# A change to a kernel

A Trainium2 kernel in Tile. Each change is traced through the code before it is run; then its result is given, and at the end why.

## The inputs

The reference program's inputs, by name, type and shape:

~~~text
x: float32 [128, 128, 2048]
itok_B_0_15: int32 [128]
itok_B_8_3872: int32 [128]
L0_cond_weights: float32 [16, 128, 128]
L1_cond_log_dt: float32 [128]
L1_cond_C: float32 [128, 64, 2]
L1_cond_log_A_real: float32 [128, 64]
L1_cond_A_imag: float32 [128, 64]
L1_cond_D: float32 [128]
~~~

## The kernel

This version passes the check below.

~~~python
import math
from contextlib import ExitStack, nullcontext
import concourse.bass as bass
import concourse.tile as tile
from concourse import mybir
from concourse.masks import make_identity
F32 = mybir.dt.float32
FR = mybir.dt.float32r
I32 = mybir.dt.int32
U8 = mybir.dt.uint8
AF = mybir.ActivationFunctionType
ALU = mybir.AluOpType
PSUM = bass.MemoryType.PSUM
DRAM = bass.MemoryType.DRAM
P = 128
NB = 128
T = 2048
SEGS = (4, 4)
NSEG = len(SEGS)
HG = 8
NPIECE = 16
NREP = 32
FILL = (4, 4)
PRIO = 200
PACE = 4
GEN1 = 5
PINS = "av"
SWAP = [k ^ 1 for k in range(32)]
NST = 64
SEG0 = [2 * P * sum(SEGS[:k]) for k in range(NSEG)]
MAGIC = 12582912.0
LOG2E = 1.4426950408889634
LN2_HI = 0.693359375
LN2_LO = -2.12194440e-4
def _inv2pi():
    v = 1.0 / (2.0 * math.pi)
    c1 = math.floor(v * 2**14) / 2**14
    c2 = math.floor((v - c1) * 2**26) / 2**26
    return c1, c2, v - c1 - c2
C1, C2, C3 = _inv2pi()
def _body(ctx, tc, x, cond, lens, w0, log_dt, cmat, log_ar, a_im, dvec, out):
    nc = tc.nc
    H = P
    const = ctx.enter_context(tc.tile_pool(name="const", bufs=1))
    dram = ctx.enter_context(tc.tile_pool(name="dram", bufs=1, space=DRAM))
    ps_y = ctx.enter_context(tc.tile_pool(name="ps_y", bufs=1, space=PSUM))
    ps_u = ctx.enter_context(tc.tile_pool(name="ps_u", bufs=2, space=PSUM))
    ps_a = ctx.enter_context(tc.tile_pool(name="ps_a", bufs=4, space=PSUM))
    xin_pool = ctx.enter_context(tc.tile_pool(name="xin", bufs=3))
    wb_pool = ctx.enter_context(tc.tile_pool(name="wb", bufs=4))
    xt_d = [dram.tile([H, P, n, P], F32, name=f"xt{s}") for s, n in enumerate(2 * m for m in SEGS)]
    kp_d = dram.tile([H, 383], F32, name="kp_d")
    rep_d = [dram.tile([NREP, HG, 383], F32, name=f"rep{g}") for g in range(H // HG)]
    tab_d = dram.tile([H // HG, P, 6, HG * 16], F32, name="tab_d")
    car_d = [dram.tile([H, P, NB], F32, name=f"car{s}") for s in range(NSEG - 1)]
    ident = const.tile([P, P], F32, name="ident")
    make_identity(nc, ident)
    lr = const.tile([P, H], F32, name="lr")
    li = const.tile([P, H], F32, name="li")
    mask = [const.tile([P, 2, m, NB], U8, name=f"mask{s}") for s, m in enumerate(SEGS)]
    gidx = const.tile([1, NB], I32, name="gidx")
    wsb = const.tile([P, 16, P], F32, name="wsb")
    def bcast(src, n):
        return bass.AP(tensor=src.tensor, offset=src.offset, ap=[[0, P], [1, n]])
    pinned = [False]
    picks = []
    def pin(ins):
        return tc.keep_in_program_order(ins) if pinned[0] else ins
    def dma(*args):
        return pin(nc.sync.dma_start(*args))
    def mm(*args, **kw):
        return pin(nc.tensor.matmul(*args, **kw))
    def tr(*args):
        return pin(nc.tensor.transpose(*args))
    def acopy(*args):
        return pina(nc.scalar.copy(*args))
    def vec(op, *args):
        return pinv(getattr(nc.vector, op)(*args))
    def pina(ins):
        return tc.keep_in_program_order(ins) if pinned[0] and "a" in PINS else ins
    def pinv(ins):
        return tc.keep_in_program_order(ins) if pinned[0] and "v" in PINS else ins
    class First:
        def __init__(self, s, pools):
            self.s, self.pools = s, pools
            self.nch = 2 * SEGS[s]
            self.bs = P // self.nch
            self.ng = NB // self.bs
            self.banks = self.nch // 4
            self.xb = 8 // self.nch
            self.n = NB * self.banks
            self.at = 0
            self.fetched = 0
            self.xi, self.wb = {}, {}
            self.stage = None
        def fetch(self):
            s, b0 = self.s, self.fetched * self.xb
            if b0 >= NB:
                return
            assert self.fetched <= (self.at // self.banks) // self.xb + 2
            self.fetched += 1
            ts = self.nch * P
            xi = xin_pool.tile([P, self.xb, ts], F32, tag="xi", name=f"xi{s}_{b0}")
            dma(xi, x[b0 : b0 + self.xb, :, SEG0[s] : SEG0[s] + ts].rearrange("b c t -> c b t"))
            for k in range(self.xb):
                b = b0 + k
                wb = wb_pool.tile([P, P], F32, tag="wb", name=f"wb{s}_{b}")
                with tc.issue_after(picks[-4].ins) if len(picks) >= 4 else nullcontext():
                    at = nc.gpsimd.value_load(gidx[0:1, b : b + 1], min_val=0, max_val=15 * P)
                    picks.append(
                        pin(nc.gpsimd.tensor_copy(wb, wsb.rearrange("p k d -> p (k d)")[:, bass.ds(at, P)]))
                    )
                self.xi[b], self.wb[b] = xi[:, k], wb
        def unit(self, ahead=2):
            b, half = divmod(self.at, self.banks)
            g, bi = divmod(b, self.bs)
            if bi == 0 and half == 0:
                self.stage = self.pools[g % len(self.pools)].tile([P, H, self.nch, self.bs], F32, tag="stage", name=f"stage{self.s}_{g}")
            while self.fetched <= b // self.xb + ahead and self.fetched * self.xb < NB:
                self.fetch()
            ps = ps_a.tile([P, 4, P], F32, tag="aux", name=f"l0_{self.s}_{b}_{half}")
            for k in range(4):
                c = half * 4 + k
                mm(ps[:, k, :], self.xi[b][:, c * P : (c + 1) * P], self.wb[b], start=True, stop=True)
            acopy(self.stage[:, :, half * 4 : half * 4 + 4, bi].rearrange("p d c -> p c d"), ps)
            self.at += 1
            if bi == self.bs - 1 and half == self.banks - 1:
                stores.extend((self.s, g, self.stage, k) for k in range(NPIECE))
    stores = []
    def store():
        if stores:
            s, g, stage, k = stores.pop(0)
            q = H // NPIECE
            hs = slice(k * q, (k + 1) * q)
            dma(
                xt_d[s][hs, :, g, :].rearrange("h t n -> t h n"),
                stage[:, hs].rearrange("p h c b -> p h (c b)"),
            )
    def prep(pool, tabp):
        v = nc.vector
        def small(name, w=NST, dt=F32, tag=None):
            return pool.tile([P, w], dt, tag=tag or name, name=name)
        nc.sync.dma_start(wsb, w0.rearrange("k c d -> c k d"))
        v.tensor_tensor(wsb, wsb, ident[:, None, :].to_broadcast([P, 16, P]), ALU.add)
        nc.sync.dma_start(gidx, cond.rearrange("(o b) -> o b", o=1))
        v.tensor_scalar(gidx, gidx, P, None, ALU.mult)
        yield
        lni = small("ci2", NB, I32)
        nc.sync.dma_start(lni, bcast(lens, NB))
        lnf = small("lnf", NB)
        v.tensor_copy(lnf, lni)
        ti = small("ti", T // P, I32)
        nc.gpsimd.iota(ti, [[P, T // P]], base=0, channel_multiplier=1)
        tf = small("tf", T // P)
        v.tensor_copy(tf, ti)
        for s in range(NSEG):
            for c in range(2 * SEGS[s]):
                k = SEG0[s] // P + c
                v.tensor_scalar(mask[s][:, c % 2, c // 2, :], lnf, tf[:, k : k + 1], None, ALU.is_gt)
        yield
        ldt = small("ldt", 1)
        nc.sync.dma_start(ldt, log_dt.rearrange("(h o) -> h o", o=1))
        cc = small("cc", 2 * NST)
        nc.sync.dma_start(cc, cmat.rearrange("h n r -> h (n r)"))
        la = small("la")
        nc.sync.dma_start(la, log_ar)
        ai = small("ai")
        nc.sync.dma_start(ai, a_im)
        def exp_parts(xv, w, tag):
            n, r, u = (pool.tile([P, 16 * NST], F32, tag="b4", bufs=6, name=f"e{k}_{tag}")[:, :w] for k in range(3))
            v.tensor_scalar(r, xv, -87.0, 88.0, ALU.max, ALU.min)
            v.tensor_scalar(n, r, LOG2E, MAGIC, ALU.mult, ALU.add)
            v.tensor_scalar(n, n, -MAGIC, None, ALU.add)
            v.scalar_tensor_tensor(r, n, -LN2_HI, r, ALU.mult, ALU.add)
            v.scalar_tensor_tensor(r, n, -LN2_LO, r, ALU.mult, ALU.add)
            v.tensor_scalar(u, r, 1.0 / 5040, None, ALU.mult)
            for k in (720, 120, 24, 6, 2):
                v.scalar_tensor_tensor(u, u, 1.0 / k, r, ALU.add, ALU.mult)
            v.scalar_tensor_tensor(r, u, 1.0, r, ALU.add, ALU.mult)
            sc = pool.tile([P, 16 * NST], I32, tag="b4", bufs=6, name=f"i_{tag}")
            v.tensor_scalar(sc[:, :w], n, 127.0, 8388608.0, ALU.add, ALU.mult)
            return r, sc[:, :w].bitcast(F32)
        def rnd(dst, src, grid=1.0):
            v.tensor_scalar(dst, src, MAGIC * grid, None, ALU.add)
            v.tensor_scalar(dst, dst, -MAGIC * grid, None, ALU.add)
        dt = small("dt", 1)
        p_, s_ = exp_parts(ldt, 1, "dt")
        v.scalar_tensor_tensor(dt, p_, 1.0, s_, ALU.add, ALU.mult)
        ea = small("ea")
        p_, s_ = exp_parts(la, NST, "la")
        v.scalar_tensor_tensor(ea, p_, 1.0, s_, ALU.add, ALU.mult)
        re = small("re")
        v.tensor_scalar(re, ea, dt[:, 0:1], -1.0, ALU.mult, ALU.mult)
        th = small("th")
        v.tensor_scalar(th, ai, dt[:, 0:1], None, ALU.mult)
        yield
        th1r = small("th1", NST, FR)
        v.tensor_copy(th1r, th)
        th1 = th1r.bitcast(F32)
        th2 = small("th2")
        v.tensor_sub(th2, th, th1)
        a0 = small("a0")
        a1 = small("a1")
        a2 = small("a2")
        fhi = small("fhi")
        flo = small("flo")
        v.tensor_scalar(a0, th1, C1, None, ALU.mult)
        rnd(a1, a0)
        v.tensor_sub(a0, a0, a1)
        v.tensor_scalar(a1, th2, C1, None, ALU.mult)
        v.scalar_tensor_tensor(a1, th1, C2, a1, ALU.mult, ALU.add)
        v.tensor_scalar(a2, th2, C2, None, ALU.mult)
        v.scalar_tensor_tensor(a2, th, C3, a2, ALU.mult, ALU.add)
        v.tensor_add(fhi, a0, a1)
        rnd(fhi, fhi, 2.0**-12)
        v.tensor_sub(a0, a0, fhi)
        v.tensor_add(a0, a0, a1)
        v.tensor_add(flo, a0, a2)
        yield
        NP9 = 9 * NST
        ang = pool.tile([P, 2, NP9], F32, tag="ang", name="ang")
        g = ang[:, 0, :]
        q = ang[:, 1, :]
        for k in range(9):
            v.tensor_scalar(g[:, k * NST : (k + 1) * NST], fhi, float(2**k), None, ALU.mult)
        rnd(q, g)
        v.tensor_sub(g, g, q)
        for k in range(9):
            gk = g[:, k * NST : (k + 1) * NST]
            v.scalar_tensor_tensor(gk, flo, float(2**k), gk, ALU.mult, ALU.add)
        rnd(q, g)
        v.tensor_sub(g, g, q)
        v.tensor_scalar(q, g, 0.25, None, ALU.add)
        tmp = pool.tile([P, 16 * NST], F32, tag="b4", bufs=6, name="tmp9")[:, :NP9]
        rnd(tmp, q)
        v.tensor_sub(q, q, tmp)
        v.tensor_scalar(ang, ang, 2.0 * math.pi, None, ALU.mult)
        v.tensor_scalar(ang, ang, -3.1415925, 3.1415925, ALU.max, ALU.min)
        yield
        sh = small("sh")
        nc.scalar.activation(sh, g[:, :NST], AF.Sin, scale=0.5)
        nc.scalar.activation(ang, ang, AF.Sin)
        sn, cs = g, q
        rem = pool.tile([P, 16 * NST], F32, tag="b4", bufs=6, name="rem")[:, :NP9]
        for k in range(9):
            v.tensor_scalar(rem[:, k * NST : (k + 1) * NST], re, float(2**k), None, ALU.mult)
        p_, s_ = exp_parts(rem, NP9, "mag")
        er = small("er")
        v.tensor_scalar(a0, s_[:, :NST], -1.0, None, ALU.add)
        v.tensor_mul(a1, p_[:, :NST], s_[:, :NST])
        v.tensor_add(a0, a0, a1)
        v.tensor_mul(a0, a0, cs[:, :NST])
        v.tensor_mul(a1, sh, sh)
        v.scalar_tensor_tensor(er, a1, -2.0, a0, ALU.mult, ALU.add)
        v.scalar_tensor_tensor(rem, p_, 1.0, s_, ALU.add, ALU.mult)
        v.tensor_mul(sn, sn, rem)
        v.tensor_mul(cs, cs, rem)
        yield
        def pw(k):
            return cs[:, k * NST : (k + 1) * NST], sn[:, k * NST : (k + 1) * NST]
        ccv = cc.rearrange("p (n r) -> p n r", r=2)
        c0, c1 = ccv[:, :, 0], ccv[:, :, 1]
        ei = pw(0)[1]
        nr, ni, csr, csi, cpr = (
            small(n, tag=t) for n, t in (("nr", "th"), ("ni", "th2"), ("csr", "flo"), ("csi", "la"), ("cpr", "re"))
        )
        cpi = small("cpi")
        v.tensor_mul(nr, c0, er)
        v.tensor_mul(a0, c1, ei)
        v.tensor_sub(nr, nr, a0)
        v.tensor_mul(ni, c0, ei)
        v.tensor_mul(a0, c1, er)
        v.tensor_add(ni, ni, a0)
        den = small("den", tag="fhi")
        v.tensor_mul(den, ea, ea)
        v.tensor_mul(a0, ai, ai)
        v.tensor_add(den, den, a0)
        v.tensor_mul(csr, ni, ai)
        v.tensor_mul(a0, nr, ea)
        v.tensor_sub(csr, csr, a0)
        v.tensor_mul(csi, ni, ea)
        v.tensor_mul(a0, nr, ai)
        v.tensor_add(csi, csi, a0)
        v.tensor_scalar(csi, csi, -1.0, None, ALU.mult)
        v.reciprocal(a1, den)
        v.tensor_mul(csr, csr, a1)
        v.tensor_mul(csi, csi, a1)
        yield
        def cmul(o_r, o_i, x_r, x_i, y_r, y_i, t):
            v.tensor_mul(o_r, x_r, y_r)
            v.tensor_mul(t, x_i, y_i)
            v.tensor_sub(o_r, o_r, t)
            v.tensor_mul(o_i, x_r, y_i)
            v.tensor_mul(t, x_i, y_r)
            v.tensor_add(o_i, o_i, t)
        l1r, l1i = pw(0)
        cmul(cpr, cpi, csr, csi, l1r, l1i, a0)
        gr, gi, hr, hi, zr, zi = (pool.tile([P, 16, NST], F32, tag="b4", bufs=6, name=f"pw{k}") for k in range(6))
        def scratch():
            return pool.tile([P, 8, NST], F32, tag="t2", name="ctmp")
        def cmul16(o, x, y):
            y = [a[:, None, :].to_broadcast([P, 8, NST]) for a in y]
            ctmp = scratch()
            for k in range(2):
                c = slice(8 * k, 8 * k + 8)
                cmul(o[0][:, c], o[1][:, c], x[0][:, c], x[1][:, c], *y, ctmp)
        def powers(o_r, o_i, k0):
            ctmp = scratch()
            v.memset(o_r[:, 0, :], 1.0)
            v.memset(o_i[:, 0, :], 0.0)
            b_r, b_i = pw(k0)
            v.tensor_copy(o_r[:, 1, :], b_r)
            v.tensor_copy(o_i[:, 1, :], b_i)
            for lev in range(1, 4):
                n = 2**lev
                b_r, b_i = (a[:, None, :].to_broadcast([P, n, NST]) for a in pw(k0 + lev))
                cmul(o_r[:, n : 2 * n, :], o_i[:, n : 2 * n, :], o_r[:, :n, :], o_i[:, :n, :],
                     b_r, b_i, ctmp[:, :n, :])
        powers(gr, gi, 0)
        yield
        powers(hr, hi, 4)
        yield
        def emit_table(idx, rows, name):
            tab = tabp.tile([P, H, 16], F32, tag="tab", name=f"tab_{name}")
            for qd in range(4):
                asm = pool.tile([P, 4, NST, 2], F32, tag="t2", name=f"asm_{name}_{qd}")
                for r, (src, f) in enumerate(rows):
                    v.tensor_scalar(asm[:, :, :, r], src[:, qd * 4 : qd * 4 + 4, :], f, None, ALU.mult)
                pt = ps_y.tile([P, 4, H], F32, tag=f"y{qd % 2}", name=f"pt_{name}_{qd}")
                for k in range(4):
                    nc.tensor.transpose(pt[:, k, :], asm[:, k].rearrange("p n r -> p (n r)"), ident)
                nc.scalar.copy(tab[:, :, qd * 4 : qd * 4 + 4].rearrange("p h k -> p k h"), pt)
                yield tab
            if idx is not None:
                nc.sync.dma_start(
                    tab_d[:, :, idx, :].rearrange("g p n -> p g n"),
                    tab.rearrange("p (g h) k -> p g (h k)", h=HG),
                )
        def run_table(holder, *args):
            for tab in emit_table(*args):
                holder[0] = tab
                yield
        hold = [None]
        yield from run_table(hold, 4, ((hr, 2.0), (hi, -2.0)), "a1c")
        a1c = hold[0]
        cmul16((zr, zi), (gr, gi), (csr, csi))
        yield
        yield from run_table(hold, None, ((zr, 1.0), (zi, 1.0)), "cg")
        cg = hold[0]
        zt = pool.tile([P, 127], F32, tag="zt", name="zt")
        v.memset(zt, 0.0)
        nc.sync.dma_start(kp_d[:, 0:127], zt)
        d1 = pool.tile([1, H], F32, tag="d1", name="d1")
        nc.sync.dma_start(d1, dvec.rearrange("(o h) -> o h", o=1))
        v.tensor_scalar(d1, d1, 1.0, None, ALU.add)
        for q4 in range(4):
            kp = ps_u.tile([16, 32, 16], F32, tag="u", name=f"kp{q4}")
            hq = slice(q4 * 32, q4 * 32 + 32)
            for k in range(32):
                h = q4 * 32 + k
                nc.tensor.matmul(kp[:, k, :], a1c[:, h, :], cg[:, h, :], start=True, stop=True)
            ksb = pool.tile([16, 32, 16], F32, tag="t2", name=f"ksb{q4}")
            nc.scalar.copy(ksb, kp)
            v.tensor_add(ksb[0:1, :, 0], ksb[0:1, :, 0], d1[:, hq])
            nc.sync.dma_start(kp_d[hq, 127:383].rearrange("h (i j) -> i h j", j=16), ksb)
            yield
        cmul16((zr, zi), (hr, hi), (cpr, cpi))
        yield
        yield from run_table(hold, 0, ((gr, 1.0), (gr, 1.0)), "gr")
        yield from run_table(hold, 1, ((gi, 1.0), (gi, 1.0)), "gi")
        yield from run_table(hold, 2, ((zr, 1.0), (zi, 1.0)), "a1b")
        yield from run_table(hold, 3, ((zi, -1.0), (zr, 1.0)), "a2b")
        yield from run_table(hold, 5, ((hi, -2.0), (hr, -2.0)), "a2c")
        asm = pool.tile([P, 4, NST, 2], F32, tag="t2", name="asm_l")
        b_r, b_i = pw(8)
        for r in range(2):
            v.tensor_copy(asm[:, 0, :, r], b_r)
            v.tensor_scalar(asm[:, 1, :, r], b_i, 2.0 * r - 1.0, None, ALU.mult)
        pt = ps_y.tile([P, 4, H], F32, tag="y0", name="pt_l")
        for k in range(2):
            nc.tensor.transpose(pt[:, k, :], asm[:, k].rearrange("p n r -> p (n r)"), ident)
        nc.scalar.copy(lr, pt[:, 0, :])
        nc.scalar.copy(li, pt[:, 1, :])
        yield
    stage_pool = ctx.enter_context(tc.tile_pool(name="stage", bufs=1))
    with ExitStack() as st:
        stage_pool0 = st.enter_context(tc.tile_pool(name="stage0", bufs=1))
        prep_pool = st.enter_context(tc.tile_pool(name="prep", bufs=1))
        tab_pool = st.enter_context(tc.tile_pool(name="tabp", bufs=2))
        gen = prep(prep_pool, tab_pool)
        next(gen)
        first = First(0, (stage_pool0, stage_pool))
        done = False
        for k in range(first.n):
            first.unit()
            store()
            if k % PACE == 0 and not done and next(gen, 0) == 0:
                done = True
        for _ in gen:
            pass
        for _ in range(2):
            store()
    with ExitStack() as st:
        xs_pool = st.enter_context(tc.tile_pool(name="xs", bufs=3))
        s_pool = st.enter_context(tc.tile_pool(name="st", bufs=2))
        xr_pool = st.enter_context(tc.tile_pool(name="xr", bufs=3))
        o_pool = st.enter_context(tc.tile_pool(name="o", bufs=2))
        w_pool = st.enter_context(tc.tile_pool(name="wts", bufs=2))
        g_pool = st.enter_context(tc.tile_pool(name="gen", bufs=1))
        units = [(s, h) for s in range(NSEG) for h in range(H)]
        U = {}
        def w_load(s, h0):
            if s == 0 and h0 % HG == 0:
                dma(
                    rep_d[h0 // HG],
                    bass.AP(tensor=kp_d[0:1, 0:1].tensor, offset=kp_d[h0 : h0 + 1, 0:1].offset,
                            ap=[[0, NREP], [383, HG], [1, 383]]),
                )
            if h0 % HG == 0:
                tabs = w_pool.tile([P, 6, HG, 16], F32, tag="tabs", name=f"tabs{s}_{h0}")
                dma(tabs.rearrange("p a h k -> p a (h k)"), tab_d[h0 // HG])
                U["tabs"] = tabs
            traw = g_pool.tile([P, 2, 256], F32, tag="traw", bufs=2, name=f"traw{s}_{h0}")
            for q in range(0, P, NREP):
                r0 = rep_d[h0 // HG][0:1, h0 % HG : h0 % HG + 1, 127 - q : 128 - q]
                dma(
                    traw[q : q + NREP],
                    bass.AP(tensor=r0.tensor, offset=r0.offset, ap=[[HG * 383 - 1, NREP], [383, 2], [1, 256]]),
                )
            U[(s, h0, "l")] = (U["tabs"], traw)
        def w_gen(s, h0):
            tabs, traw = U[(s, h0, "l")]
            k0 = h0 % HG
            tmp = g_pool.tile([P, 2, 16, 16], F32, tag="gtmp", name=f"gtmp{s}_{h0}")
            d3 = [P, 16, 16]
            made = []
            for a1, a2, rev, name in ((2, 3, True, "bt"), (4, 5, False, "cr")):
                o = g_pool.tile([P, 2, 16, 16], F32, tag=name, name=f"{name}{s}_{h0}")
                made.append(o)
                if name == "cr":
                    U[(s, h0, "g")] = (traw, *made)
                for k in range(2):
                    x1, x2, g1, g2 = (tabs[:, i, k0 + k, :] for i in (a1, a2, 0, 1))
                    if rev:
                        x1, x2, g1, g2 = (a[:, ::-1] for a in (x1, x2, g1, g2))
                    i1, i2 = (a[:, :, None].to_broadcast(d3) for a in (x1, x2))
                    j1, j2 = (a[:, None, :].to_broadcast(d3) for a in (g1, g2))
                    yield pin(nc.gpsimd.tensor_tensor(o[:, k], i1, j1, ALU.mult))
                    yield pin(nc.gpsimd.tensor_tensor(tmp[:, k], i2, j2, ALU.mult))
                yield pin(nc.gpsimd.tensor_tensor(o, o, tmp, ALU.add))
        gens = []
        def gen_some(k):
            while gens and k > 0:
                if next(gens[0], None) is None:
                    gens.pop(0)
                else:
                    k -= 1
        def w_parts(s, h0, name, shape, src):
            hi = w_pool.tile(shape, FR, tag=name + "h", name=f"{name}h{s}_{h0}")
            acopy(hi, src)
            lo = w_pool.tile(shape, FR, tag=name + "l", name=f"{name}l{s}_{h0}")
            for k in range(2):
                w = U.setdefault((s, h0 + k, "w"), {})
                w[name + "h"], w[name + "l"] = hi[:, k], lo[:, k]
            return lambda: vec("tensor_sub", lo, src, hi.bitcast(F32))
        def w_split_b(s, h0):
            bt = U[(s, h0, "g")][1]
            pb = ps_a.tile([P, 2, 2, P], F32, tag="aux", name=f"pb{s}_{h0}")
            for k in range(2):
                for half in range(2):
                    tr(pb[:, k, half, :], bt[:, k, half * 8 : half * 8 + 8, :].rearrange("p i j -> p (i j)"), ident)
            los.append(w_parts(s, h0, "b", [P, 2, 2, P], pb))
        def w_split_tc(s, h0):
            traw, bt, cr = U.pop((s, h0, "g"))
            U.pop((s, h0, "l"))
            los.append(w_parts(s, h0, "t", [P, 2, 256], traw))
            los.append(w_parts(s, h0, "c", [P, 2, 256], cr.rearrange("p h i j -> p h (i j)")))
        los = []
        def w_split_lo():
            while los:
                los.pop(0)()
        def load(u):
            s, h = u
            nch = 2 * SEGS[s]
            xr = xr_pool.tile([P, nch, P], F32, tag="xr", name=f"xr{s}_{h}")
            dma(xr, xt_d[s][h])
            U[(*u, "xr")] = xr
        def carry_load(u):
            s, h = u
            sr = s_pool.tile([P, SEGS[s], NB], F32, tag="sr", bufs=3, name=f"sr{s}_{h}")
            if s > 0:
                dma(sr[:, 0, :], car_d[s - 1][h])
            U[(*u, "sr")] = sr
        def split(u):
            s, h = u
            m = SEGS[s]
            bs = P // (2 * m)
            xr = U.pop((*u, "xr")).rearrange("p g (c r b) -> p g c r b", r=2, b=bs)
            xp = xs_pool.tile([P, 2, m, NB], F32, tag="xp", bufs=4, name=f"xp{s}_{h}")
            for r in range(2):
                acopy(
                    xp[:, r].rearrange("p c (g b) -> p c g b", b=bs),
                    xr[:, :, :, r, :].rearrange("p g c b -> p c g b"),
                )
            xh = xs_pool.tile([P, 2, m * NB], FR, tag="xh", name=f"xh{s}_{h}")
            for r in range(2):
                acopy(xh[:, r], xp[:, r].rearrange("p c b -> p (c b)"))
            U[(*u, "x")] = (xp, xh)
        def split_lo(u):
            s, h = u
            xp, xh = U[(*u, "x")]
            xl = xs_pool.tile([P, 2, SEGS[s] * NB], FR, tag="xl", name=f"xl{s}_{h}")
            for r in range(2):
                vec("tensor_sub", xl[:, r], xp[:, r].rearrange("p c b -> p (c b)"), xh[:, r].bitcast(F32))
            U[(*u, "x")] = (xp, xh, xl)
        def bmm(u):
            w = U[(*u, "w")]
            xp, xh, xl = U[(*u, "x")]
            pu = ps_u.tile([P, SEGS[u[0]], NB], F32, tag="u", name=f"u{u[0]}_{u[1]}")
            puf = pu.rearrange("p c b -> p (c b)")
            ops = [(w["bh"], xh), (w["bh"], xl), (w["bl"], xh)]
            k = 0
            for r in range(2):
                for a, b in ops:
                    mm(puf, a[:, r, :], b[:, r, :], start=k == 0, stop=k == 5, skip_group_check=True)
                    k += 1
            U[(*u, "u")] = pu
        def chain(u, k):
            s, h = u
            last = k == SEGS[s] - 1
            if k >= SEGS[s] or (last and s == NSEG - 1):
                return
            pu, sr = U[(*u, "u")], U[(*u, "sr")]
            dst = sr[:, k + 1, :] if not last else s_pool.tile([P, NB], F32, tag="co", bufs=3, name=f"co{s}_{h}")
            with tc.high_priority(offset=PRIO):
                if s == 0 and k == 0:
                    acopy(dst, pu[:, k, :])
                else:
                    sw = s_pool.tile([P, NB], F32, tag="sw", name=f"sw{s}_{h}_{k}")
                    vec("stream_shuffle", sw, sr[:, k, :], SWAP)
                    vec("scalar_tensor_tensor", dst, sr[:, k, :], lr[:, h : h + 1], pu[:, k, :], ALU.mult, ALU.add)
                    vec("scalar_tensor_tensor", dst, sw, li[:, h : h + 1], dst, ALU.mult, ALU.add)
            if last:
                U[(*u, "co")] = dst
        def carry_store(u):
            s, h = u
            co = U.pop((*u, "co"), None)
            if co is not None:
                dma(car_d[s][h], co)
        def ssplit(u):
            s, h = u
            m = SEGS[s]
            sr = U[(*u, "sr")]
            k0 = 1 if s == 0 else 0
            sh = s_pool.tile([P, m, NB], FR, tag="sh", name=f"sh{s}_{h}")
            sl = s_pool.tile([P, m, NB], FR, tag="sl", name=f"sl{s}_{h}")
            acopy(sh[:, k0:], sr[:, k0:])
            pin(nc.gpsimd.tensor_sub(sl[:, k0:], sr[:, k0:], sh[:, k0:].bitcast(F32)))
            U[(*u, "s")] = (sh, sl, k0)
        def tmm(u, part):
            w = U[(*u, "w")]
            xp, xh, xl = U[(*u, "x")]
            if part == 0:
                U[(*u, "y")] = tuple(
                    ps_y.tile([P, SEGS[u[0]], NB], F32, tag=f"y{r}", name=f"y{r}_{u[0]}_{u[1]}") for r in range(2)
                )
            dst, c, r, start = ((0, 0, 0, True), (1, 1, 0, True), (1, 0, 1, False))[part]
            d = U[(*u, "y")][dst].rearrange("p c b -> p (c b)")
            for k, (a, b) in enumerate(((w["th"], xh), (w["th"], xl), (w["tl"], xh))):
                mm(d, a[:, c * P : (c + 1) * P], b[:, r, :], start=start and k == 0, stop=False, skip_group_check=True)
        def cmm(u, par):
            w = U[(*u, "w")]
            sh, sl, k0 = U[(*u, "s")]
            d = U[(*u, "y")][par][:, k0:].rearrange("p c b -> p (c b)")
            for k, (a, b) in enumerate(((w["ch"], sh), (w["ch"], sl), (w["cl"], sh))):
                mm(d, a[:, par * P : (par + 1) * P], b[:, k0:].rearrange("p c b -> p (c b)"),
                   start=False, stop=k == 2, skip_group_check=True)
        def merge(u, par):
            xp = U[(*u, "x")][0]
            vec("copy_predicated", xp[:, par], mask[u[0]][:, par], U[(*u, "y")][par])
        def outz(u, part):
            s, h = u
            nch = 2 * SEGS[s]
            if part >= nch // 2:
                return
            xp = U[(*u, "x")][0]
            if part == 0:
                U[(*u, "o")] = o_pool.tile([P, nch, P], F32, tag="o", name=f"o{s}_{h}")
            if part % 2 == 0:
                U[(*u, "z")] = ps_a.tile([P, 4, P], F32, tag="aux", name=f"z{s}_{h}_{part}")
            o, z = U[(*u, "o")], U[(*u, "z")]
            for k in range(2):
                c = 2 * part + k
                tr(z[:, c % 4, :], xp[:, c % 2, c // 2, :], ident)
            if part % 2 == 1:
                acopy(o[:, part * 2 - 2 : part * 2 + 2, :], z)
        def out_store(u):
            s, h = u
            o = U[(*u, "o")]
            dma(out[:, h, SEG0[s] : SEG0[s] + 2 * P * SEGS[s]], o.rearrange("p c t -> p (c t)"))
            for key in ("w", "x", "u", "sr", "s", "y", "o", "z"):
                U.pop((*u, key), None)
        n = len(units)
        def at(i, f, *args):
            if 0 <= i < n:
                f(units[i], *args)
        def pair(i, f):
            if 0 <= i < n and units[i][1] % 2 == 0:
                f(*units[i])
        pinned[0] = True
        for i in (0, 2):
            pair(i, w_load)
        gens.append(w_gen(0, 0))
        gen_some(99)
        for i in range(4):
            at(i, load)
        for i in range(2):
            at(i, carry_load)
            at(i, split)
            at(i, split_lo)
        pair(0, w_split_b)
        pair(0, w_split_tc)
        w_split_lo()
        pair(4, w_load)
        gens.append(w_gen(0, 2))
        gen_some(99)
        at(0, bmm)
        for k in range(4):
            at(0, chain, k)
        at(0, ssplit)
        first = None
        for i, u in enumerate(units):
            s, h = u
            if h == 0 and s + 1 < NSEG:
                first = First(s + 1, (stage_pool,))
                period = (H - 8) // first.ng
            todo = 0
            if first is not None:
                g, ph = divmod(h, period)
                if g < first.ng:
                    nf = FILL[s]
                    np_ = period - nf
                    if ph < np_:
                        want = NPIECE - (NPIECE * (ph + 1)) // np_
                        while len(stores) > want:
                            store()
                        if ph == np_ - 1:
                            while first.fetched * first.xb < min(NB, first.at // first.banks + 3 * first.xb):
                                first.fetch()
                    else:
                        ph -= np_
                        todo = (32 * (ph + 1)) // nf - (32 * ph) // nf
                else:
                    store()
                    store()
            else:
                store()
                store()
            def l0(left):
                nonlocal todo
                want = (todo_all * left) // 7
                while todo > want:
                    first.unit()
                    todo -= 1
            todo_all = todo
            at(i + 4, load)
            at(i - 1, carry_store)
            at(i - 2, out_store)
            at(i + 2, carry_load)
            at(i - 1, merge, 0)
            at(i - 1, merge, 1)
            at(i + 2, split)
            at(i + 1, bmm)
            for k in range(4):
                at(i + 1, chain, k)
            at(i + 2, split_lo)
            l0(6)
            at(i, tmm, 0)
            at(i - 1, outz, 0)
            l0(5)
            pair(i + 2, w_split_b)
            pair(i + 4, lambda *u: gens.append(w_gen(*u)))
            gen_some(GEN1)
            at(i, tmm, 1)
            at(i - 1, outz, 1)
            l0(4)
            at(i, tmm, 2)
            at(i + 1, ssplit)
            at(i - 1, outz, 2)
            pair(i + 2, w_split_tc)
            w_split_lo()
            pair(i + 6, w_load)
            l0(3)
            at(i, cmm, 0)
            at(i - 1, outz, 3)
            l0(2)
            at(i, cmm, 1)
            gen_some(5 - GEN1)
            l0(1)
            l0(0)
            if h == H - 1 and first is not None:
                assert first.at == first.n
                first = None
        at(n - 1, merge, 0)
        at(n - 1, merge, 1)
        for part in range(4):
            at(n - 1, outz, part)
        at(n - 2, out_store)
        at(n - 1, out_store)
_INS = ["x", "itok_B_0_15", "itok_B_8_3872", "L0_cond_weights", "L1_cond_log_dt", "L1_cond_C",
        "L1_cond_log_A_real", "L1_cond_A_imag", "L1_cond_D"]
def kernel(**inputs):
    import numpy as np
    import concourse.bacc as bacc
    from concourse.bass_utils import run_bass_kernel_spmd
    nc = bacc.Bacc("TRN2", target_bir_lowering=False, num_devices=1)
    arrays, args = {}, []
    for name in _INS:
        a = np.ascontiguousarray(inputs[name])
        arrays[f"in_{name}"] = a
        args.append(nc.dram_tensor(f"in_{name}", a.shape, mybir.dt.from_np(a.dtype), kind="ExternalInput").ap())
    args.append(nc.dram_tensor("out_0", (NB, P, T), F32, kind="ExternalOutput").ap())
    with ExitStack() as es:
        tc = es.enter_context(tile.TileContext(nc))
        with ExitStack() as ctx:
            _body(ctx, tc, *args)
    r = run_bass_kernel_spmd(nc, [arrays], core_ids=[0])
    return r.results[0]["out_0"]
~~~

## The check

Each version is built for the chip and then run in the instruction-level simulator with its race detector on. The run must end, and the outputs must be finite and agree with the reference within bounds. A version can fail by a data race, a semaphore race, a deadlock, NaN or inf, wrong values, a read of memory that it has not written, or a refusal by the build. The simulator fills memory that was never written with NaN and refuses most reads of bytes that still belong to an earlier tile. Tile gives a tile its slot at its first write; tiles of one tag take their slots in the order in which the code first writes them, while other ready work may be reordered; a deadlock over slots is found when the kernel is built.

## Change 1, to the kernel above

~~~diff
--- before.py
+++ after.py
@@ -24,7 +24,7 @@
 PRIO = 200
 PACE = 4
 GEN1 = 5
-PINS = "av"
+PINS = "v"
 SWAP = [k ^ 1 for k in range(32)]
 NST = 64
 SEG0 = [2 * P * sum(SEGS[:k]) for k in range(NSEG)]
@@ -477,8 +477,8 @@
             los.append(w_parts(s, h0, "c", [P, 2, 256], cr.rearrange("p h i j -> p h (i j)")))
         los = []
         def w_split_lo():
-            while los:
-                los.pop(0)()
+            if los:
+                return los.pop(0)()
         def load(u):
             s, h = u
             nch = 2 * SEGS[s]
@@ -491,7 +491,7 @@
             if s > 0:
                 dma(sr[:, 0, :], car_d[s - 1][h])
             U[(*u, "sr")] = sr
-        def split(u):
+        def split_x(u):
             s, h = u
             m = SEGS[s]
             bs = P // (2 * m)
@@ -502,7 +502,11 @@
                     xp[:, r].rearrange("p c (g b) -> p c g b", b=bs),
                     xr[:, :, :, r, :].rearrange("p g c b -> p c g b"),
                 )
-            xh = xs_pool.tile([P, 2, m * NB], FR, tag="xh", name=f"xh{s}_{h}")
+            U[(*u, "x")] = xp
+        def split_h(u):
+            s, h = u
+            xp = U[(*u, "x")]
+            xh = xs_pool.tile([P, 2, SEGS[s] * NB], FR, tag="xh", name=f"xh{s}_{h}")
             for r in range(2):
                 acopy(xh[:, r], xp[:, r].rearrange("p c b -> p (c b)"))
             U[(*u, "x")] = (xp, xh)
@@ -510,9 +514,9 @@
             s, h = u
             xp, xh = U[(*u, "x")]
             xl = xs_pool.tile([P, 2, SEGS[s] * NB], FR, tag="xl", name=f"xl{s}_{h}")
+            U[(*u, "x")] = (xp, xh, xl)
             for r in range(2):
-                vec("tensor_sub", xl[:, r], xp[:, r].rearrange("p c b -> p (c b)"), xh[:, r].bitcast(F32))
-            U[(*u, "x")] = (xp, xh, xl)
+                yield vec("tensor_sub", xl[:, r], xp[:, r].rearrange("p c b -> p (c b)"), xh[:, r].bitcast(F32))
         def bmm(u):
             w = U[(*u, "w")]
             xp, xh, xl = U[(*u, "x")]
@@ -525,21 +529,22 @@
                     mm(puf, a[:, r, :], b[:, r, :], start=k == 0, stop=k == 5, skip_group_check=True)
                     k += 1
             U[(*u, "u")] = pu
-        def chain(u, k):
+        def chain(u, k, fill=lambda: None):
             s, h = u
             last = k == SEGS[s] - 1
             if k >= SEGS[s] or (last and s == NSEG - 1):
                 return
             pu, sr = U[(*u, "u")], U[(*u, "sr")]
             dst = sr[:, k + 1, :] if not last else s_pool.tile([P, NB], F32, tag="co", bufs=3, name=f"co{s}_{h}")
-            with tc.high_priority(offset=PRIO):
-                if s == 0 and k == 0:
-                    acopy(dst, pu[:, k, :])
-                else:
-                    sw = s_pool.tile([P, NB], F32, tag="sw", name=f"sw{s}_{h}_{k}")
-                    vec("stream_shuffle", sw, sr[:, k, :], SWAP)
-                    vec("scalar_tensor_tensor", dst, sr[:, k, :], lr[:, h : h + 1], pu[:, k, :], ALU.mult, ALU.add)
-                    vec("scalar_tensor_tensor", dst, sw, li[:, h : h + 1], dst, ALU.mult, ALU.add)
+            if s == 0 and k == 0:
+                acopy(dst, pu[:, k, :])
+            else:
+                sw = s_pool.tile([P, NB], F32, tag="sw", name=f"sw{s}_{h}_{k}")
+                vec("stream_shuffle", sw, sr[:, k, :], SWAP)
+                vec("scalar_tensor_tensor", dst, sr[:, k, :], lr[:, h : h + 1], pu[:, k, :], ALU.mult, ALU.add)
+                fill()
+                vec("scalar_tensor_tensor", dst, sw, li[:, h : h + 1], dst, ALU.mult, ALU.add)
+                fill()
             if last:
                 U[(*u, "co")] = dst
         def carry_store(u):
@@ -614,13 +619,17 @@
         gen_some(99)
         for i in range(4):
             at(i, load)
+        for i in range(3):
+            at(i, carry_load)
+            at(i, split_x)
+            at(i, split_h)
         for i in range(2):
-            at(i, carry_load)
-            at(i, split)
-            at(i, split_lo)
+            for _ in split_lo(units[i]):
+                pass
         pair(0, w_split_b)
         pair(0, w_split_tc)
-        w_split_lo()
+        for _ in range(3):
+            w_split_lo()
         pair(4, w_load)
         gens.append(w_gen(0, 2))
         gen_some(99)
@@ -666,33 +675,41 @@
             at(i + 4, load)
             at(i - 1, carry_store)
             at(i - 2, out_store)
-            at(i + 2, carry_load)
-            at(i - 1, merge, 0)
+            at(i + 3, carry_load)
             at(i - 1, merge, 1)
-            at(i + 2, split)
             at(i + 1, bmm)
-            for k in range(4):
-                at(i + 1, chain, k)
-            at(i + 2, split_lo)
+            xlo = split_lo(units[i + 2]) if i + 2 < n else iter(())
+            def lo_x():
+                next(xlo, None)
+            def lo_w():
+                w_split_lo()
             l0(6)
+            at(i + 1, chain, 0, lo_w if h % 2 else lambda: None)
             at(i, tmm, 0)
             at(i - 1, outz, 0)
             l0(5)
             pair(i + 2, w_split_b)
             pair(i + 4, lambda *u: gens.append(w_gen(*u)))
             gen_some(GEN1)
+            at(i + 1, chain, 1, lo_x)
             at(i, tmm, 1)
             at(i - 1, outz, 1)
             l0(4)
+            pair(i + 2, w_split_tc)
+            pair(i + 5, w_load)
             at(i, tmm, 2)
-            at(i + 1, ssplit)
             at(i - 1, outz, 2)
-            pair(i + 2, w_split_tc)
-            w_split_lo()
-            pair(i + 6, w_load)
             l0(3)
+            if h % 2 == 0:
+                lo_w()
+            at(i + 1, chain, 2)
             at(i, cmm, 0)
             at(i - 1, outz, 3)
+            at(i + 1, chain, 3)
+            at(i, merge, 0)
+            at(i + 3, split_x)
+            at(i + 1, ssplit)
+            at(i + 3, split_h)
             l0(2)
             at(i, cmm, 1)
             gen_some(5 - GEN1)
@@ -701,7 +718,6 @@
             if h == H - 1 and first is not None:
                 assert first.at == first.n
                 first = None
-        at(n - 1, merge, 0)
         at(n - 1, merge, 1)
         for part in range(4):
             at(n - 1, outz, part)
~~~

### Trace

1. The diff, hunk by hunk.
 - `PINS` goes from "av" to "v": ScalarE copies lose `keep_in_program_order`. PE, sync, GpSimd and vector instructions keep it.
 - `w_split_lo` runs one entry of `los` per call instead of all of them.
 - `split` becomes `split_x` (tag `xp`) and `split_h` (tag `xh`).
 - `split_lo` becomes a generator (tag `xl`).
 - `chain` gains `fill`, loses the priority offset, and keeps tags `sr`, `sw`, `co`.
 - The prologue makes three `carry_load`, `split_x` and `split_h`, two `split_lo`, and three calls of `w_split_lo`.
 - In the loop, `carry_load` and the splits move to i+3, `merge(.,0)` to iteration i, the chain steps are spread out, and `w_load` goes to i+5.
 - The tail drops `merge(n-1, 0)`.

2. Do the earlier splits still fit their slots? `xp` has 4 buffers. In iteration i, `split_x(i+3)` takes the slot of xp(i-1), whose last reads are the transposes of `outz(i-1, 3)`, emitted above it. `xh` has 3: xh(i+3) takes the slot of xh(i), last read by `tmm(i, 2)`, also above. `xl` has 3: xl(i+2) replaces xl(i-1), last read in iteration i-1. `xr` has 3: `load(i+4)` replaces xr(i+1), split in iteration i-2. All of these hold.

3. `sr`, 3 buffers: `carry_load(i+3)` replaces sr(i). Its readers are the chain of unit i and `ssplit(i)`, all in iteration i-1. For s=1 the DMA reads `car_d[0][h]`, stored over 120 iterations earlier. Nothing circular here.

4. Does the tuple in `U[(*u, "x")]` have the right form at each read? `split_x` stores a bare tile, `split_h` makes a pair, and `split_lo` unpacks that pair on its first `next` and stores the triple. In iteration i, `chain(i+1, 1, lo_x)` calls `fill` twice, so both halves of xl(i+2) are written before `bmm(i+2)` in iteration i+1. At i=254 and 255 `xlo` is `iter(())`. The names are in order.

5. `merge(i, 0)` now stands between `cmm(i, 0)` and `cmm(i, 1)`. It reads y0, finished by `stop=k == 2` of par 0. y1 is another tile, and two live PSUM tiles never share a bank. It overwrites xp[:,0], while the bmm and tmm operands are xh and xl, already made. `outz` needs both halves merged, and `merge(i-1, 1)` precedes it. Unit n-1 gets its merge 0 inside iteration n-1, so dropping the tail line is consistent.

6. Are the weight residuals all written? Each pair appends three entries: `los.append(w_parts(s, h0, "b", ...))`, then "t" and "c". The drains are `if h % 2 == 0: lo_w()` (one) and, at odd h, `at(i + 1, chain, 0, lo_w if h % 2 else lambda: None)`. The latter counts two only where `fill()` is reached, and both `fill()` lines are in the else branch of `if s == 0 and k == 0:`. For s=0 and k=0 only `acopy(dst, pu[:, k, :])` runs. So in segment 0 an odd iteration drains nothing: three in, one out per pair.

7. First trips. The prologue drains pair 0 completely (three calls).
 - Iteration 0: b2, t2, c2 are appended and b2 runs.
 - Iteration 1: chain(2, 0) calls no fill. `bmm(2)` reads bh and bl of pair 2, both written.
 - Iteration 2: `tmm(2, 0)` reads `w["tl"]` of pair 2 before its `tensor_sub` is emitted. b4, t4, c4 are appended and t2 runs.
 - Iteration 4: c2 runs. Iteration 6: b4 runs, although `bmm(4)` read bl of pair 4 in iteration 3.
 
 In code order these matmuls precede the only writer of their operand, so that is a read of unwritten memory if the program reaches the simulator.

8. Does the late drain also hold slots? `cr` is in `g_pool`, bufs=1. cr of pair 2 is read by the ch copy and by c2, `vec("tensor_sub", lo, src, ...)`, now in iteration 4. The generator for pair 4 is appended in iteration 0. `gen_some(GEN1)` with 5 does the five bt steps there, and the five cr steps in iteration 1. The first cr write of pair 4 is thus a pinned GpSimd instruction of iteration 1 that waits for c2 of iteration 4.

9. What lies behind that write? In iteration 1, later on GpSimd, comes `pin(nc.gpsimd.tensor_sub(sl...))` of `ssplit(2)`. `cmm(2, 0)` in iteration 2 reads that `sl`. `merge(2, 0)`, a pinned vector instruction of iteration 2, reads the y0 it completes. c2 is pinned on the vector engine behind it, in iteration 4. The ring is: cr(4) write → c2 → merge(2,0) → cmm(2,0) → sl(2) → cr(4) write. Each link is a slot, a data edge or a pinned order, so reordering the unpinned ScalarE copies cannot open it.

10. This blocks too, but later.

11. Remaining places. At s=1 the drain is three per pair, but the backlog from segment 0 would persist. `pair(i + 5, w_load)` acts at odd i, and the prologue loaded pairs 0, 2 and 4. Iteration 1 loads pair 6, whose generator is appended in iteration 2. `traw` has 2 buffers, and pair 4's load in the prologue follows pair 0's drain. Pair 6's load would need traw of pair 2, read by t2 in iteration 2. The sync queue waits there, with out and carry stores behind it, a further hold.

12. Weighing. The cause is `fill()` missing from the s=0, k=0 branch. It gives two faults: matmuls reading tl, bl and cl tiles before their writes, and a ring over the single `cr` slot. The ring is certain on every schedule and is found when the kernel is built, before the simulator could refuse the unwritten read. An earlier complaint about the unwritten operand during building remains possible, as the printed lines do not show how a read with no slot is treated. The forecast is a slot deadlock.

Verdict before the run: it deadlocks (chance of passing: 3 in 100).

### Result

The version deadlocked.

~~~text
DeadlockException: Deadlock detected!
Tile wb1_4_5398 (needed by I-5408, InstTensorCopy from kernel.py::111) is waiting for a slot of tag 'wb' of pool 'wb' (bufs=4); all of that tag's slots are held by wb1_0_5172, wb1_1_5185, wb1_2_5198, wb1_3_5340.
Tile cr0_4_4395 (needed by I-4396, InstTensorTensor from kernel.py::448) is waiting for a slot of tag 'cr' of pool 'gen' (bufs=1); all of that tag's slots are held by cr0_2_4265.
Tile xp0_5_4535 (needed by I-4536, InstTensorCopy from kernel.py::76) is waiting for a slot of tag 'xp' of pool 'xs' (bufs=4); all of that tag's slots are held by xp0_1_4217, xp0_2_4224, xp0_3_4360, xp0_4_4441.
Tile th0_6_4687 (needed by I-4688, InstTensorCopy from kernel.py::76) is waiting for a slot of tag 'th' of pool 'wts' (bufs=2); all of that tag's slots are held by th0_2_4337, th0_4_4506.
If the tiles on a line above must be live at the same time, raise bufs= for their tag or give some of them another tag.
  line 739, in kernel: with ExitStack() as es:
~~~

## Trying a fix

Steps 6, 8 and 9 found this fault: the message's cr0_4, waiting at I-4396 from line 448 for the single slot held by cr0_2, is their ring. The wb, xp and th lines are stalls behind it. Both missing fills belong in the s=0, k=0 branch.

~~~diff
--- before.py
+++ after.py
@@ -539,4 +539,6 @@
             if s == 0 and k == 0:
                 acopy(dst, pu[:, k, :])
+                fill()
+                fill()
             else:
                 sw = s_pool.tile([P, NB], F32, tag="sw", name=f"sw{s}_{h}_{k}")
~~~

Every pair now drains b in its even iteration and t, c in the odd one, before cr of the next pair, before its tmm, and before traw is reloaded. The first chain step adds no slot or space. The risk left is the segment boundary, where sr of unit 128 is written before sr of units 126 and 127; counted through, three buffers still suffice. The new order of the unpinned copies is less certain. Chance of passing: 85 in 100.

The patched version passed the check.

The patch cures the fault and undoes nothing of the change; it passed the check and was not run on a chip. In segment 0 the two fills run back to back, with no chain step between them. "Every pair" is false for pair 0, which the prologue drains. That the wb line is a stall "behind it" is likely, not shown. The printed callers show no other missing fill.

## Why change 1 failed

The deciding rule is in the code and the message: a tag with one buffer gives its slot to the next tile only after the last reader of the earlier one, and `g_pool` has `bufs=1`. Before the change `while los` emptied the list at each call. That call stood in the iteration that appended the entries, ahead of the next pair's `cr` steps, whatever branch `chain` took.

On a chip. The build stops while the instructions are being ordered, so no program exists and nothing reaches a chip.

The trace in hindsight. The forecast of a slot deadlock was right. Step 6 decided it, and steps 7 to 9 turn it into the `cr` hold that the message prints.

Step 6 is false at one place: "in segment 0 an odd iteration drains nothing". At i=127, `chain(128, 0)` has s=1 and calls `fill()` twice. This is long after the stop. Step 3 is false for segment 0 where it lets `carry_load(i+3)` take the slot: with s=0 that call writes nothing, and `sr` gets its slot at `acopy(dst, pu[:, k, :])` in `chain`. Its conclusion, that nothing is circular there, stands.

Step 9's pinned links remain likely: the message does not print them. It lists `wb1_0` to `wb1_3` as holding slots, although their copies come later on pinned GpSimd than the waiting `cr0_4` write; the printed lines do not explain this.

The second fault of step 7, matmuls ahead of the `tl`, `bl` and `cl` writes, is not in the message, so no run showed it by itself. The patched version lacks it: b runs in the even iteration and t and c in the odd one, ahead of the matmuls that read them. The same two calls remove the holds of steps 10 and 11.

To carry over. When a drain loop becomes one item per callback, count items queued against callbacks actually reached, on every branch of the caller, before the next instruction that reads what those items write or that needs the slot of a tile they read.
